# A change to a kernel

A Trainium2 kernel in raw Bass. Each change is traced through the code before it is run; then its result is given, and at the end why.

## The inputs

From the reference program:

~~~python
kernel_name = 'mk_flamingo_gated_d4_seqx_r8_5d793d'
~~~

The reference program's inputs, by name, type and shape:

~~~text
x: float32 [4, 256, 256]
ctx_2048: float32 [4, 256, 256]
g_xattn: float32 [4]
g_ffn: float32 [4]
L0_ffn_router_weight: float32 [8, 256]
L0_ffn_sh_gate: float32 [1024, 256]
L0_ffn_sh_up: float32 [1024, 256]
L0_ffn_sh_down: float32 [256, 1024]
L0_ffn_r_gate: float32 [128, 256]
L0_ffn_r_up: float32 [128, 256]
L0_ffn_r_down: float32 [256, 128]
L1_xattn_Wi: float32 [768, 16]
L1_xattn_bi: float32 [16]
L1_xattn_Wf: float32 [768, 16]
L1_xattn_bf: float32 [16]
L1_xattn_ln_scale: float32 [256]
L1_ffn_gate_w: float32 [8, 256]
L1_ffn_gate_proj: float32 [8, 176, 256]
L1_ffn_up_proj: float32 [8, 176, 256]
L1_ffn_down_proj: float32 [8, 256, 176]
L2_ffn_gate_w: float32 [8, 256]
L2_ffn_w1: float32 [8, 128, 256]
L2_ffn_w2: float32 [8, 256, 128]
L2_ffn_w3: float32 [8, 128, 256]
L2_ffn_ws1: float32 [128, 256]
L2_ffn_ws2: float32 [256, 128]
L2_ffn_ws3: float32 [128, 256]
L3_ffn_weight: float32 [256, 256]
L3_ffn_bias: float32 [256]
~~~

## The kernel

This version passes the check below. Parts that the changes do not touch are left out, as marked.

~~~python
from contextlib import ExitStack
import numpy as np
import concourse.bass as bass
from concourse import mybir
F32 = mybir.dt.float32
F32R = mybir.dt.float32r
BF16 = mybir.dt.bfloat16
I32 = mybir.dt.int32
ALU = mybir.AluOpType
ACT = mybir.ActivationFunctionType
X = mybir.AxisListType.X
P = 128
B, S, C = 4, 256, 256
NT = B * S // P
TB = S // P
KC = C // P
H, DH = 16, 16
PAIRS = H // 2
HV = 32
H3, D3 = 8, 32
E = 8
BLK = 3 * C
FFN_BLOCKS = (9, 11, 9)
FFN_FIRST = (0, 9, 20)
WBLOCKS = 29
EARLY, LATE = (4, 4, 1), 3
SECOND = (4, 4, 0)
WR = 4
# ... lines 29 to 36 stand in the diff
ROLES = ("q1", "q2", "k1", "k2", "q31", "q32", "k31", "k32", "m1", "m2", "n1", "n2")
C_OH = C_ROLE + len(ROLES)
C_HALF = C_OH + B * H
C_FIRST = C_HALF + 2
C_REP = C_FIRST
C_BD = C_REP + 4 * P
C_REV = C_BD + 8 * 17
C_ONE = C_REV + E
C_N = C_ONE + C
# ... lines 46 to 78 left out
    for part, expert in enumerate(([0] * P, [x // 176 for x in range(11 * P)], [x // P for x in range(8 * P)])):
        at = B_SEL + SEL_FIRST[part] * P
        g[:3 * E, at:at + len(expert)] = p[:3 * E, None] % E == np.array(expert)[None, :]
    return f, g
class Signal:
    def __init__(self, sem, name, known, step=1):
        self.sem, self.step, self.count = sem, step, 0
        self.known = known.setdefault(name, {})
        self.seen = {}
    def tick(self, *event):
        assert self.step > 1 or event not in self.seen, event
        self.count += self.step
        self.seen[event] = self.count
        self.known[event] = self.count
        return self.sem, self.step
    def at(self, *event):
        if self.known.get("checked") and event not in self.known:
            print("UNKNOWN", self.sem, event)
        return self.sem, self.known.get(event, 1)
    def last(self):
        return self.sem, self.count
def flamingo(nc, known, x_in, ctx_in, ctxT_in, k01_in, k3_in, wff_in, wr_in, wg_in, gb_in, g_in, lns_in,
             w3_in, b3_in, cf_in, cb_in, out, layers=8):
    with ExitStack() as stack:
# ... lines 103 to 114 left out
        rawk = sb("rawk", [P, 2, 2048])
# ... lines 116 to 119 left out
        tmpf = sb("tmpf", [P, 6, 512])
# ... lines 121 to 124 left out
        small = sb("small", [P, 992])
        nat = sb("nat", [P, TB, H, 17])
        stacks = sb("stacks", [P, 2, C], F32R)
        cf = sb("cf", [P, C_N])
# ... lines 129 to 137 left out
        lns = sb("lns", [P, C])
# ... lines 139 to 143 left out
        tw3 = sb("tw3", [P, NT, 3, E], BF16)
# ... lines 145 to 162 left out
        hm, sq = (rows[:, 2 * n:2 * n + 2, :] for n in range(2))
        vb = vaug[:].rearrange("p u t h d -> p (u t h d)").bitcast(BF16)
        vf = vaug[:].rearrange("p u t h d -> p (u t h d)")
# ... lines 166 to 199 left out
        items, bank_of = [], {}
        for part in range(3):
# ... lines 202 to 220 left out
        def _(sp):
# ... lines 222 to 232 left out
            sp.dma_start(cf[:, 0:C_FIRST], cf_in[:, 0:C_FIRST]).then_inc(*s_cf.tick("first"))
# ... lines 234 to 238 left out
            sp.dma_start(cf[:, C_FIRST:], cf_in[:, C_FIRST:]).then_inc(*s_small.tick(1))
# ... lines 240 to 264 left out
            sp.wait_ge(*s_out.last())
        @block.tensor
        def _(pe):
# ... lines 268 to 271 left out
            def transpose_queries(l, b, g, bank):
                pe.wait_ge(*(s.xrep_done.at(l, b) if l or b else s.xrep_first.at()))
                free(bank)
                for q in range(2):
                    for t in range(TB):
                        pair = 2 * g + q
                        src = xrep[:, t, 2 * pair:2 * pair + 2, :, :].rearrange("p h r d -> p (h r d)")
                        mm = pe.transpose(ps[:, bank, q * C + t * P:q * C + (t + 1) * P], src, ident)
                mm.then_inc(*s.pe_q.tick(l, b, g))
                bank_read[bank] = s.q_st.at(l, b, g)
# ... lines 282 to 380 left out
            def tokens_T(l, b, bank):
                pe.wait_ge(*s.xn_done.at(l, b))
                free(bank)
                for k in range(KC):
                    for t in range(TB):
                        mm = pe.transpose(ps[:, bank, k * S + t * P:k * S + (t + 1) * P],
                                          xn[:, b, t, k * P:(k + 1) * P], ident)
                mm.then_inc(*s.pe_xT.tick(l, b))
# ... lines 389 to 406 left out
            def feed_forward(part):
# ... lines 408 to 426 left out
                def hidden(i):
                    f, hh = items[part][i]
                    w = FFN_FIRST[part] + f
# ... lines 430 to 433 left out
                    for what, col, sig, reader in (("g", 0, s.pe_g, s.a1_done), ("u", 2 * P, s.pe_u, s.u_done)):
# ... lines 435 to 437 left out
                        for k in range(KC):
                            for wt, xt in ((whi, xTh), (wlo, xTh), (whi, xTl)):
                                mm = pe.matmul(ps[:, bank, :], wt[:, w % WR, col + k * P:col + (k + 1) * P],
                                               xt[:, k, hh * HALF:(hh + 1) * HALF], start=n == 0, stop=n == 5)
                                n += 1
                        mm.then_inc(*sig.tick(part, i))
                        bank_read[bank] = reader.at(part, i)
# ... lines 445 to 451 stand in the diff
                        mm = pe.transpose(ps[0:3 * E, bank, 0:S].bitcast(BF16)[:, t * P:(t + 1) * P],
                                          tw3[:, 4 * half + t, :, :].rearrange("p a e -> p (a e)"), identb)
# ... lines 454 to 456 left out
                def down(i):
                    f, hh = items[part][i]
                    w = FFN_FIRST[part] + f
                    pe.wait_ge(*s.h_lo.at(part, i))
                    for tt in range(4):
                        t = 4 * hh + tt
                        n = 0
                        for ht, wt in ((hhi, whi), (hlo, whi), (hhi, wlo)):
                            mm = pe.matmul(ps[:, t // 2, (t % 2) * C:(t % 2 + 1) * C],
                                           ht[:, i % 3, tt * P:(tt + 1) * P], wt[:, w % WR, 4 * P:BLK],
# ... lines 467 to 482 left out
            def attention1():
# ... lines 484 to 494 left out
                for b in range(B):
                    tokens_T(2, b, 4 + b)
# ... lines 497 to 500 left out
                        for kt in (0, 1):
                            mm = gate_products(b, which, kt, xT32, False, kt == 1)
# ... lines 503 to 508 stand in the diff
                    mm = pe.transpose(ps[:, 2, e * P:(e + 1) * P], tmpf[:, 0, e * P:(e + 1) * P], ident)
                mm.then_inc(*s.pe_E.tick())
# ... lines 511 to 563 left out
                def earlier(b):
# ... lines 565 to 568 left out
                                       kvbd[:, j * 136:(j + 1) * 136], start=j == 0, stop=True,
                                       skip_group_check=True)
                    mm.then_inc(*s.pe_hoff.tick(b))
# ... lines 572 to 578 stand in the diff
                for b in range(B):
                    pe.wait_ge(*s.vaug_done.at(2, b))
                    for pair in range(PAIRS + 2):
# ... lines 582 to 584 left out
                        if b == 0 and pair == 1:
                            pe.wait_ge(*s.wmx.at("diag"))
                            pe.matmul(ps[:, 7, P:P + 16], cf[0:16, C_ONE:C_ONE + P], wdiag, start=True,
# ... lines 588 to 600 left out
                            tokens_of(1, pair - PAIRS)
                    out_transposes(2, b, 3)
                if layers > 3:
# ... lines 604 to 610 stand in the diff
                        for t in range(TB):
                            mm = pe.transpose(ps[:, bank, :].bitcast(BF16)[:, k * S + t * P:k * S + (t + 1) * P],
                                              xqn[:, b % 2, t, k * P:(k + 1) * P], identb)
                    mm.then_inc(*s.pe_qT.tick(4, b))
# ... lines 615 to 617 left out
                    for t in range(TB):
# ... lines 619 to 624 left out
                        bank_read[bank] = s.x_done.at(4, b) if t else s.v_step.at("tile", b)
            def attention3():
# ... lines 627 to 638 left out
                def queries(b, g, bank):
                    pe.wait_ge(*s.xn_done.at(6, b))
                    free(bank)
                    for o in range(2):
                        h = 2 * g + o
                        j = h % 4
                        mm = pe.matmul(ps[:, bank, o * S:(o + 1) * S], cf[:, C_REP + j * P:C_REP + (j + 1) * P],
                                       xn[:, b, h // 4, :], start=True, stop=True)
                    mm.then_inc(*s.pe_q.tick(6, b, g))
                    bank_read[bank] = s.q_st.at(6, b, g)
# ... lines 649 to 719 left out
            def products3(b):
                pe.wait_ge(*s.q_done.at(7, b))
# ... lines 722 to 727 left out
                mm.then_inc(*s.pe_qT.tick(7, b))
# ... lines 729 to 737 left out
            pe.wait_ge(*s_cf.last())
# ... lines 739 to 755 left out
        def _(act):
            copy, exp, tanh = ACT.Copy, ACT.Exp, ACT.Tanh
            def act_op(out_, in_, func, tick, **kw):
                return nc.scalar.activation(out_, in_, func, **kw).then_inc(*tick)
# ... lines 760 to 764 left out
            def queries(l, b, g, bank, name):
                act.wait_ge(*s.pe_q.at(l, b, g))
                if g >= 2:
                    act.wait_ge(*s.q_st.at(l, b, g - 2))
                elif b:
                    act.wait_ge(*s.q_st.at(l, b - 1, 2 + g))
                act_op(qtmp[:, g % 2, :], ps[:, bank, :], copy, s.q_hi.tick(l, b, g), scale=role(name))
# ... lines 772 to 824 left out
            def tokens_T(l, b, dst, bank, sig):
                act.wait_ge(*s.pe_xT.at(l, b))
                act_op(dst[:, :, b * S:(b + 1) * S], ps[:, bank, :].rearrange("p (k s) -> p k s", k=KC), copy,
                       sig.tick(l, b))
# ... lines 829 to 834 left out
            def feed_forward(part):
                n = 2 * FFN_BLOCKS[part]
                def scaled(i):
# ... lines 838 to 840 left out
                def token_weights(i):
                    if part == 2 and i < n and scaled(i):
                        act.wait_ge(*s.pe_bc.at(part, i))
                        if i >= 2 and scaled(i - 2):
                            act.wait_ge(*s.u_done.at(part, i - 2))
                        act_op(tmpf[:, 4 + i % 2, :], ps[:, bank_of["bc", part, i], :], copy, s.bc_sb.tick(part, i))
                def half_tanh(i):
                    if part == 2 and scaled(i):
                        act.wait_ge(*s.a1_done.at(part, i))
                        src = tmpf[:, 2 + i % 2, :]
# ... lines 851 to 855 left out
                    act_op(tmpf[:, i % 2, :], src, tanh, s.th_done.tick(part, i), scale=0.5)
                def high(i):
                    act.wait_ge(*final(i))
# ... lines 859 to 873 stand in the diff
                for i in range(n):
# ... lines 875 to 882 stand in the diff
                        act_op(twT[0:3 * E, half * HALF:(half + 1) * HALF],
                               ps[0:3 * E, bank_of["tw", part, half], 0:S].bitcast(BF16), copy,
# ... lines 885 to 891 left out
                    if part == 1 and i in K3_ITEMS:
                        keys(3, K3_ITEMS.index(i), "k31")
                high(n - 1)
            def attention1():
# ... lines 896 to 901 stand in the diff
                act_op(rows[:, 2, :], rows[:, 2, :], ACT.Ln, s.a_step.tick("ln"), bias=1.0)
                act.wait_ge(*s.gate_done.at("ag"))
                act_op(stA, rows[:, 4, :], copy, s.a_step.tick("sa"), scale=role("m1"))
# ... lines 905 to 911 stand in the diff
                        i = b * PAIRS + pair
                        if pair < PAIRS:
# ... lines 914 to 916 left out
                            act_op(tmpf[:, i % 5 + 1, :], ps[:, 2 + pair % 2, :], exp, s.p_done.tick(2, b, pair))
                        if 6 <= pair < 10 and b + 1 < B:
                            queries(2, b + 1, pair - 6, 4 + pair % 2, "q1")
# ... lines 920 to 928 left out
            def natural(b, g):
                act.wait_ge(*s.pe_o.at(2, b, g))
                if b:
                    act.wait_ge(*s.v_step.at("nat", b - 1))
# ... lines 933 to 935 left out
            def attention2():
                for b in range(B):
                    act.wait_ge(*s.v_step.at("ix", b // 2))
# ... lines 939 to 942 left out
                    ins.then_inc(*s.a_step.tick("y", b))
                for b in range(B):
                    quantised(4, b)
            def quantised(l, b):
                act.wait_ge(*s.pe_qT.at(l, b))
# ... lines 948 to 977 left out
            act.wait_ge(*s_cf.last())
# ... lines 979 to 999 left out
        def _(pool):
            def rounded(dst, src, tick):
                return nc.gpsimd.tensor_scalar(dst, src, 1.0, 0.0, ALU.mult, ALU.add).then_inc(*tick)
            def rstd_of(l, b):
                pool.wait_ge(*s.v_step.at("ve", l, b))
                nc.gpsimd.tensor_tensor(rstd[:, b * TB:(b + 1) * TB], ve[:, b * TB:(b + 1) * TB],
                                        cf[:, C_HALF:C_HALF + 2], ALU.pow).then_inc(*s.rstd_done.tick(l, b))
            def values(l, b):
# ... lines 1008 to 1011 left out
                nc.gpsimd.tensor_scalar(vaug[:, b % 2, :, :, 0:DH],
                                        ctx[:, b * TB:(b + 1) * TB, :].rearrange("p t (h d) -> p t h d", h=H),
                                        1.0, 0.0, ALU.mult, ALU.add).then_inc(*s.vaug_done.tick(l, b))
            def clear_queries(l, u):
                zeros = qbd.bitcast(F32)
                pool.wait_ge(*s.g_step.last())
                nc.gpsimd.memset(zeros[0:64, u, 1::2, :], 0.0).then_inc(*s.g_step.tick("z", l, u))
# ... lines 1019 to 1039 stand in the diff
                if w >= WR:
                    old = w - WR
                    part = max(p for p in range(3) if FFN_FIRST[p] <= old)
                    pool.wait_ge(*s.pe_down.at(part, items[part].index((old - FFN_FIRST[part], 1))))
                rounded(whi[:, w % WR, :], raww[:, w % RR, :], s.w_hi.tick(w))
                pool.wait_ge(*s.w_hi.at(w))
                nc.gpsimd.tensor_tensor(wlo[:, w % WR, :], raww[:, w % RR, :], whi[:, w % WR, :].bitcast(F32),
# ... lines 1047 to 1052 stand in the diff
                        pool.wait_ge(*s.pe_down.at(part, i - 3))
                    nc.gpsimd.tensor_tensor(hlo[:, i % 3, :], tmpf[:, 2 + i % 2, :], hhi[:, i % 3, :].bitcast(F32),
# ... lines 1055 to 1065 stand in the diff
                following = 2 * part + 2
                if layers > following:
# ... lines 1068 to 1077 stand in the diff
            rstd_of(0, 1)
            clear_queries(0, 1)
            nc.gpsimd.memset(vaug[:], 0.0).then_inc(*s.g_step.tick("va"))
            pool.wait_ge(*s.g_step.at("va"))
            nc.gpsimd.memset(vaug[:, :, :, :, DH:DH + 1], 1.0).then_inc(*s.g_step.tick("one"))
            pool.wait_ge(*s_ctx.at())
            pool.wait_ge(*s.g_step.at("one"))
            values(0, 0)
            rstd_of(0, 2)
            values(0, 1)
            rstd_of(0, 3)
            nc.gpsimd.memset(twT[:], 0.0).then_inc(*s.g_step.tick("twT"))
            for w in range(WR - 1):
                split_weights(w)
# ... lines 1092 to 1098 left out
            if layers > 2:
# ... lines 1100 to 1104 left out
                for b in range(B):
# ... lines 1106 to 1109 left out
                    nc.gpsimd.tensor_tensor(ks.rearrange("p (h d) -> p h d", h=H),
                                            ctx[:, b * TB, :].rearrange("p (h d) -> p h d", h=H),
                                            En[:, 0, 32 * b:32 * b + H].unsqueeze(2).broadcast_to([P, H, DH]),
# ... lines 1113 to 1116 left out
                        head_rstd(b - 1)
                if layers == 3:
                    head_rstd(B - 1)
# ... lines 1120 to 1126 stand in the diff
            if layers > 5:
                feed_forward(2)
            if layers > 6:
                pass
            if layers > 7:
                for b in range(B):
                    rstd_of(7, b)
        @block.vector
        def _(dve):
            V = nc.vector
            AL = ALU
            def link(ins, *event):
                ins.then_inc(*s.v_step.tick(*(event or ("n", s.v_step.count))))
                dve.wait_ge(*s.v_step.last())
            def wait_last(sig):
                dve.wait_ge(*sig.last())
            def xt(b):
                return x[:, b * TB:(b + 1) * TB, :]
            def statistics(l, b):
                if l == 0:
                    dve.wait_ge(*sx[b].at())
                else:
                    dve.wait_ge(*s.x_done.at(l - 1, b))
                for t in range(b * TB, (b + 1) * TB):
                    ins = V.bn_stats(stats[:, t, :], x[:, t, :])
                    if t % TB == 0:
                        ins.then_inc(*s.v_step.tick("st", l, t))
                link(ins)
                for t in range(b * TB, (b + 1) * TB):
                    ins = V.bn_aggr(mv[:, t, :], stats[:, t, :])
                    if t % TB == 0:
                        ins.then_inc(*s.v_step.tick("mv", l, t))
                link(ins)
                V.tensor_scalar(ve[:, b * TB:(b + 1) * TB], mv[:, b * TB:(b + 1) * TB, 1], 1e-5, None,
                                AL.add).then_inc(*s.v_step.tick("ve", l, b))
            def normalise(l, b):
                dve.wait_ge(*s.rstd_done.at(l, b))
                if l in (3, 4, 6):
                    dve.wait_ge(*s.pe_xT.at(l - 1, b))
                if l == 7:
                    dve.wait_ge(*s.pe_q.at(6, b, 3))
                for t in range(TB):
                    tt = b * TB + t
                    ins = V.tensor_scalar(xn[:, b, t, :], x[:, tt, :], mv[:, tt, 0:1], rstd[:, tt:tt + 1],
                                          AL.subtract, AL.mult)
                    ins.then_inc(*(s.xn_done.tick(l, b) if t else s.v_step.tick("xn", l, b)))
            def replicate_first():
                dve.wait_ge(*s.rstd_done.at(0, 0))
                for t in range(TB):
# ... lines 1176 to 1178 left out
                    ins.then_inc(*(s.xrep_first.tick() if t else s.v_step.tick("xrep")))
# ... lines 1180 to 1183 left out
            def queries(l, b, g, bank):
                dve.wait_ge(*s.q_hi.at(l, b, g))
                if b >= 2:
                    dve.wait_ge(*(s.pe_b if l == 0 else s.pe_a).at(l, b - 2, 2 * g + 1))
                elif g == 0 and (l or b):
                    dve.wait_ge(*s.zeroed.at(l, b))
                for o in range(2):
                    rr = slice(64 * o, 64 * o + 64)
                    ins = V.scalar_tensor_tensor(
                        qbd[rr, b % 2, 4 * g + o:4 * g + 4:2, :], ps[rr, bank, :].rearrange("p (q s) -> p q s", q=2),
                        role("q2")[rr], qtmp[rr, g % 2, :].bitcast(F32).rearrange("p (q s) -> p q s", q=2),
                        AL.mult, AL.add)
                    ins.then_inc(*(s.q_st.tick(l, b, g) if o else s.v_step.tick("q", l, b, g)))
# ... lines 1197 to 1209 left out
            def both_rows(l, b, heads):
                wait_last(s.rowmax)
                V.tensor_copy(nm[:, b % 2, :, H:H + heads], nm[:, b % 2, :, 0:heads]).then_inc(*s.nm_done.tick(l, b))
            def outputs0(b, g):
# ... lines 1214 to 1225 left out
                if g < 3:
                    wait_last(s.v_step)
            def attention0():
# ... lines 1229 to 1242 left out
                for b in range(B):
                    for pair in range(PAIRS + 1):
# ... lines 1245 to 1267 left out
                        if layers > 1 and b == B - 1 and pair in (5, 7):
                            tokens_T(1, (pair - 5) // 2)
                if layers > 1:
                    read_logits(0, 0)
                if layers == 1:
                    outputs0(B - 1, 3)
            def tokens_T(l, b):
                dve.wait_ge(*s.xT_hi.at(l, b))
                V.tensor_tensor(xTl[:, :, b * S:(b + 1) * S], ps[:, bank_of["xT", (l - 1) // 2, b], :].rearrange("p (k s) -> p k s", k=KC),
                                xTh[:, :, b * S:(b + 1) * S].bitcast(F32), AL.subtract).then_inc(*s.xT_lo.tick(l, b))
            def cols(at, *shape):
                n = int(np.prod(shape))
                ap = small[:, at:at + n]
# ... lines 1281 to 1288 stand in the diff
                lg = ps[:, bank_of["lg", part, half], 0:64].rearrange("p (t e) -> p t e", t=4)
# ... lines 1290 to 1305 stand in the diff
                for n in range(2):
                    link(V.tensor_reduce(m[n], top, X, AL.max))
                    link(V.tensor_tensor(key, top, over_experts(m[n]), AL.is_equal))
                    link(V.tensor_tensor(key, key, rev, AL.mult))
                    link(V.tensor_reduce(kk, key, X, AL.max))
                    link(V.tensor_tensor(oh[n], rev, over_experts(kk), AL.is_equal))
                    if n == 0:
                        link(V.scalar_tensor_tensor(v2, oh[0], -3e38, v, AL.mult, AL.add))
                        top = v2
# ... lines 1315 to 1322 stand in the diff
                if part == 0:
                    link(V.memset(tw, 0.0))
                    link(V.tensor_tensor(tw[:, :, 0], r, er, AL.add))
                else:
                    link(V.tensor_tensor(u, oh[0], over_experts(r), AL.mult))
                    link(V.tensor_tensor(key, oh[1], over_experts(er), AL.mult))
                    link(V.tensor_tensor(tw, u, key, AL.add))
# ... lines 1330 to 1336 stand in the diff
                                apply_absolute_value=True).then_inc(*s.wmx.tick("max"))
            def quantise_context(c, step):
                src = ctxT[:].rearrange("p k (g c) -> p (k g) c", c=P)[:, 4 * c:4 * c + 4, :]
                if step == 0:
                    link(V.tensor_tensor(wqy.rearrange("p (g c) -> p g c", g=4), src,
                                         winv[:, 4 * c:4 * c + 4].unsqueeze(2).broadcast_to([P, 4, P]), AL.mult))
                elif step == 1:
                    link(V.tensor_scalar(wqm.bitcast(I32), wqy.bitcast(I32), 0x7F800000, None, AL.bitwise_and))
# ... lines 1345 to 1347 left out
                else:
                    V.tensor_tensor(wqT.rearrange("p k s -> p (k s)")[:, c * 512:(c + 1) * 512], wqy, wqm,
                                    AL.subtract).then_inc(*s.wq_done.tick(c))
                    wait_last(s.wq_done)
            def quantise_weights(step):
                w_max, wsc, w_inv = small[:, 928:930], small[:, 930:932], small[:, 932:934]
                if step == 0:
                    dve.wait_ge(*s_b3.last())
# ... lines 1356 to 1365 left out
            def feed_forward(part):
# ... lines 1367 to 1373 left out
                def scaled(i):
# ... lines 1375 to 1383 left out
                def hidden(i):
# ... lines 1385 to 1402 left out
                    if scaled(i):
# ... lines 1404 to 1407 left out
                if part == 2:
                    tokens_T(l, 0)
# ... lines 1410 to 1438 stand in the diff
                    if part == 2:
                        ahead = i < n and scaled(i) and scaled(i - 1)
# ... lines 1441 to 1459 left out
                for half in range(2):
# ... lines 1461 to 1463 left out
                    if layers > l + 1:
                        statistics(l + 1, 2 * half)
                        statistics(l + 1, 2 * half + 1)
                        normalise(l + 1, 2 * half)
                        normalise(l + 1, 2 * half + 1)
                    if layers > 4 and part == 1:
                        token_ranges(half)
            def attention1():
                ig, fb, e, F, a, g = (rows[:, n, :] for n in range(6))
                dve.wait_ge(*s.pe_gate.at())
                link(V.memset(small[:, 960:992], -0.5))
                link(V.tensor_scalar(ig, ps[:, 0, 0:S], gb[:, 0:1], None, AL.add))
                V.tensor_scalar(fb, ps[:, 1, 0:S], gb[:, 1:2], None, AL.add).then_inc(*s.gate_done.tick("rows"))
# ... lines 1477 to 1482 stand in the diff
                link(V.tensor_tensor(a, ig, F, AL.subtract))
                V.tensor_tensor_scan(g, cf[:, C_ONE:C_ONE + S], a, a[:, 0:1], AL.mult, AL.max).then_inc(
                    *s.v_step.tick("g"))
                wait_last(s.v_step)
                E_ = tmpf[:, 0, :]
                V.tensor_scalar(E_[:, 0:P], a[:, 0:P], g[:, P - 1:P], None, AL.subtract).then_inc(*s.gate_done.tick("ag"))
                link(V.tensor_scalar(E_[:, P:2 * P], g[:, P:S], g[:, P - 1:P], -1.0, AL.subtract, AL.mult))
                V.scalar_tensor_tensor(E_[:, S:2 * S], F, -1.0, g, AL.mult, AL.subtract).then_inc(*s.gate_done.tick("E"))
                dve.wait_ge(*s.a_step.at("sg"))
# ... lines 1492 to 1499 stand in the diff
                    *s.wmx.tick("diag"))
                for b in range(B):
                    for pair in range(PAIRS + 2):
# ... lines 1503 to 1523 left out
                        if pair == 6:
                            dve.wait_ge(*s.pe_hoff.at(b))
                            V.tensor_scalar(hoff, ps[:, 5, 0:272], DH ** -0.5, None, AL.mult).then_inc(
                                *s.v_step.tick("off", b))
                            wait_last(s.v_step)
                            h3 = hoff.rearrange("p (h d) -> p h d", h=H)
                            link(V.tensor_tensor(h3, h3, En[:, 1, 32 * b:32 * b + H].unsqueeze(2).broadcast_to([P, H, 17]),
                                                 AL.mult))
                        if 6 <= pair < 10 and b + 1 < B:
                            queries(2, b + 1, pair - 6, 4 + pair % 2)
# ... lines 1534 to 1537 left out
                        if b and pair == 3:
                            centre1(b - 1)
                        if b and pair == 5:
# ... lines 1541 to 1549 stand in the diff
                if layers > 3:
                    read_logits(1, 0)
                if layers == 3:
# ... lines 1553 to 1556 left out
                    finish1(B - 1)
            den = small[:, 864:896].rearrange("p (t h) -> p t h", t=TB)
            h4 = hm.rearrange("p t (h d) -> p t h d", h=H)
            def normalisers1(b):
# ... lines 1561 to 1563 left out
                total = nat[:, :, :, DH]
                link(V.scalar_tensor_tensor(den, total, -1.0, total, AL.mult, AL.max))
                link(V.tensor_tensor(den, den, En[:, 2:4, 32 * b:32 * b + H], AL.max))
                link(V.tensor_scalar(den, den, 1e-6, None, AL.add))
                link(V.reciprocal(den, den))
            def divide1(b):
                link(V.tensor_tensor(h4, nat[:, :, :, 0:DH], den.unsqueeze(3).broadcast_to([P, TB, H, DH]), AL.mult),
                     "nat", b)
            def centre1(b):
                link(V.tensor_reduce(den, h4, X, AL.add))
                link(V.tensor_scalar(den, den, 1.0 / DH, None, AL.mult))
                link(V.tensor_tensor(h4, h4, den.unsqueeze(3).broadcast_to([P, TB, H, DH]), AL.subtract))
            def variance1(b):
                s4 = sq.rearrange("p t (h d) -> p t h d", h=H)
                link(V.tensor_tensor(s4, h4, h4, AL.mult))
                var = small[:, 800:832].rearrange("p (t h) -> p t h", t=TB)
                link(V.tensor_reduce(var, s4, X, AL.add))
# ... lines 1581 to 1589 stand in the diff
                    link(V.tensor_tensor(scales2(b).rearrange("p (t k n) -> p t k n", t=TB, k=KC),
                                         token_scale[:, 4 * b:4 * b + 4].rearrange("p (t k) -> p t k", t=TB).unsqueeze(3).broadcast_to(
                                             [P, TB, KC, 2]),
# ... lines 1593 to 1607 stand in the diff
                        V.tensor_tensor(xqn[:, b % 2, :, :].rearrange("p t c -> p (t c)"), y, m, AL.subtract).then_inc(
                            *s.q_done.tick(b))
                        wait_last(s.q_done)
                    if b:
                        add2(b - 1)
                    if b >= 2 and layers > 5:
                        normalise(5, b - 2)
                add2(B - 1)
                if layers > 5:
                    normalise(5, B - 2)
                    normalise(5, B - 1)
            token_scale = small[:, 16:32]
            def token_ranges(half):
                cut = slice(8 * half, 8 * half + 8)
                ax, ix = small[:, 0:16][:, cut], small[:, 32:48][:, cut]
                wait_last(s.xn_done)
                for b in (2 * half, 2 * half + 1):
                    ins = V.tensor_reduce(small[:, 4 * b:4 * b + 4], xn[:, b, :, :].rearrange("p t (k c) -> p (t k) c", k=KC),
                                          X, AL.max, apply_absolute_value=True)
                    ins.then_inc(*s.v_step.tick("ax", b))
                wait_last(s.v_step)
# ... lines 1629 to 1634 left out
            def add2(b):
                cs = scales2(b)
                for t in range(TB):
                    dve.wait_ge(*s.pe_b.at(4, b, t))
                    bank = (b * TB + t) % 4
                    for k in range(KC):
                        for n in range(2):
# ... lines 1642 to 1645 left out
                            if k and n:
                                ins.then_inc(*(s.x_done.tick(4, b) if t else s.v_step.tick("tile", b)))
                            else:
                                ins.then_inc(*s.v_step.tick("add2", b, t, k, n))
                                if k == 0 and n == 1:
                                    wait_last(s.v_step)
                if layers > 5:
                    statistics(5, b)
            def attention3():
# ... lines 1655 to 1668 left out
                def outputs3(b, q):
# ... lines 1670 to 1678 left out
                    if q == 0:
                        wait_last(s.v_step)
# ... lines 1681 to 1724 left out
            def quantise_tokens(b):
# ... lines 1726 to 1734 left out
                if b >= 2:
                    dve.wait_ge(*s.pe_qT.at(7, b - 2))
                to_int8(xqn[:, b % 2, :, :].rearrange("p t c -> p (t c)"), y).then_inc(*s.q_done.tick(7, b))
# ... lines 1738 to 1751 left out
            dve.wait_ge(*s_cf.last())
# ... lines 1753 to 1756 left out
            link(V.tensor_copy(ohb[:], cf[:, C_OH:C_OH + H]), "oh")
            dve.wait_ge(*s_small.last())
# ... lines 1759 to 1777 left out
def kernel(x, ctx_2048, g_xattn, g_ffn, L0_ffn_router_weight, L0_ffn_sh_gate, L0_ffn_sh_up, L0_ffn_sh_down,
# ... lines 1779 to 1810 left out
    cf, cb = constants()
# ... lines 1812 to 1835 left out
~~~

## The check

Each version is built for the chip and then run in the instruction-level simulator with its race detector on. The run must end, and the outputs must be finite and agree with the reference within bounds. A version can fail by a data race, a semaphore race, a deadlock, NaN or inf, wrong values, a read of memory that it has not written, or a refusal by the build. The simulator fills memory that was never written with NaN and refuses most reads of bytes that still belong to an earlier tile.

## Change 1, to the kernel above

~~~diff
--- before.py
+++ after.py
@@ -29,8 +29,8 @@
 RR = 3
 HALF = 512
 NEG = -1e30
-ROUTING_ITEMS = ((8, 9), (0, 4), (1, 2))
-POOL_BATCH = 2
+ROUTING = ({8: (0, 8)}, {0: (0, 4), 4: (4, 4)}, {1: (0, 8)})
+POOL_BATCHES = (1, 2)
 K3_ITEMS = (9, 11, 18, 20)
 C_ID = 0
 C_ROLE = 128
@@ -445,7 +445,7 @@
                     if part < 2:
                         token_weights(i)
                 def weights_T(half):
-                    pe.wait_ge(*s.tw_done.at(part, half))
+                    pe.wait_ge(*s.tw_done.at(part, half if part == 1 else 0))
                     bank = bank_of["tw", part, half]
                     free(bank)
                     for t in range(4):
@@ -503,6 +503,8 @@
                 mm.then_inc(*s.pe_gate.tick())
                 for bank in (0, 1):
                     bank_read[bank] = s.gate_done.at("rows")
+                for g in range(2):
+                    transpose_queries(2, 0, g, 4 + g)
                 pe.wait_ge(*s.gate_done.at("E"))
                 free(2)
                 for e in range(4):
@@ -572,7 +574,7 @@
                     bank_read[5] = s.v_step.at("off", b)
                 for bank in (3, 6, 7):
                     free(bank)
-                for g in range(PAIRS // 2):
+                for g in range(2, PAIRS // 2):
                     transpose_queries(2, 0, g, 4 + g % 2)
                 pe.wait_ge(*s.wmx.at("max"))
                 pe.transpose(ps[0:16, 7, 0:P], wmax, ident).then_inc(*s.pe_wmax.tick())
@@ -604,7 +606,7 @@
                     logits(1, 0)
             def attention2():
                 for b in range(B):
-                    pe.wait_ge(*(s.q_pool.at() if b == POOL_BATCH else s.q_done.at(b)))
+                    pe.wait_ge(*(s.q_pool if b in POOL_BATCHES else s.q_done).at(b))
                     bank = 6 + b % 2
                     free(bank)
                     for k in range(KC):
@@ -859,15 +861,15 @@
                     if i >= 3:
                         act.wait_ge(*s.pe_down.at(part, i - 3))
                     act_op(hhi[:, i % 3, :], tmpf[:, 2 + i % 2, :], copy, s.h_hi.tick(part, i))
-                def routing(half):
+                def routing(t, count):
                     if part < 2:
-                        act.wait_ge(*s.v_step.at("e2", part, half))
-                        act_op(small[:, 400 + 4 * half:404 + 4 * half], small[:, 392 + 4 * half:396 + 4 * half], exp,
-                               s.a_step.tick("e2", part, half))
+                        act.wait_ge(*s.v_step.at("e2", part, t))
+                        act_op(small[:, 400 + t:400 + t + count], small[:, 392 + t:392 + t + count], exp,
+                               s.a_step.tick("e2", part, t))
                     else:
-                        act.wait_ge(*s.v_step.at("neg", part, half))
-                        at = 64 + 32 * half
-                        act_op(small[:, at:at + 32], small[:, at:at + 32], exp, s.a_step.tick("neg", part, half))
+                        act.wait_ge(*s.v_step.at("neg", part, t))
+                        cut = small[:, 64 + E * t:64 + E * (t + count)]
+                        act_op(cut, cut, exp, s.a_step.tick("neg", part, t))
                 if part == 2:
                     tokens_of(part, 0)
                     tokens_of(part, 1)
@@ -875,8 +877,8 @@
                     if i == SECOND[part]:
                         tokens_of(part, 2)
                         tokens_of(part, 3)
-                    if i in ROUTING_ITEMS[part]:
-                        routing(ROUTING_ITEMS[part].index(i))
+                    if i in ROUTING[part]:
+                        routing(*ROUTING[part][i])
                     if new_half(part, i):
                         half = items[part][i][1]
                         act.wait_ge(*s.pe_tw.at(part, half))
@@ -896,6 +898,8 @@
                 for b in range(B):
                     tokens_T(2, b, xT32, 4 + b, s.xT_hi)
                 replicate(2, 0)
+                for g in range(2):
+                    queries(2, 0, g, 4 + g, "q1")
                 act.wait_ge(*s.gate_done.at("abs"))
                 act_op(rows[:, 2, :], rows[:, 2, :], exp, s.a_step.tick("e"))
                 act.wait_ge(*s.a_step.at("e"))
@@ -905,7 +909,7 @@
                 act_op(stG, rows[:, 5, :], copy, s.a_step.tick("sg"), scale=role("n1"))
                 act.wait_ge(*s.pe_E.at())
                 act_op(rows[:, 6:8, :].rearrange("p a s -> p (a s)"), ps[:, 2, :], exp, s.E_done.tick())
-                for g in range(PAIRS // 2):
+                for g in range(2, PAIRS // 2):
                     queries(2, 0, g, 4 + g % 2, "q1")
                 for b in range(B):
                     for pair in range(PAIRS + 2):
@@ -1019,21 +1023,28 @@
                 pool.wait_ge(*s.g_step.last())
                 nc.gpsimd.memset(zeros[64:P, u, 0::2, :], 0.0).then_inc(*s.zeroed.tick(l, u))
                 pool.wait_ge(*s.zeroed.last())
-            def quantise_batch(b):
-                y, m = tmpf[:, b, :], tmpf[:, 5, :]
-                pool.wait_ge(*s.v_step.at("powers"))
-                nc.gpsimd.tensor_scalar(m, m, 2.0 ** -6, 1.5 * 2.0 ** 20, ALU.max, ALU.mult).then_inc(*s.g_step.tick("m"))
+            def round_tokens(b):
+                y, m = tmpf[:, b, :], tmpf[:, 3 + b, :]
+                pool.wait_ge(*s.v_step.at("powers", b))
+                nc.gpsimd.tensor_tensor(y, y, m, ALU.add).then_inc(*s.g_step.tick("y", b))
                 pool.wait_ge(*s.g_step.last())
-                nc.gpsimd.tensor_tensor(y, y, m, ALU.add).then_inc(*s.g_step.tick("y"))
-                pool.wait_ge(*s.g_step.last())
-                pool.wait_ge(*s.pe_qT.at(4, b - 2))
+                if b >= 2:
+                    pool.wait_ge(*s.pe_qT.at(4, b - 2))
                 nc.gpsimd.tensor_tensor(xqn[:, b % 2, :, :].rearrange("p t c -> p (t c)"), y, m,
-                                        ALU.subtract).then_inc(*s.q_pool.tick())
+                                        ALU.subtract).then_inc(*s.q_pool.tick(b))
             def head_rstd(b):
                 pool.wait_ge(*s.v_step.at("var", b))
+                heads = hm.rearrange("p t (h d) -> p t h d", h=H)
+                rs = small[:, 832:864].rearrange("p (t h) -> p t h", t=TB)
                 nc.gpsimd.tensor_tensor(small[:, 832:864], small[:, 800:832], small[:, 960:992],
-                                        ALU.pow).then_inc(*s.var_done.tick(b))
-                if layers > 3 and b < B - 1:
+                                        ALU.pow).then_inc(*s.g_step.tick("pow", b))
+                pool.wait_ge(*s.g_step.last())
+                nc.gpsimd.tensor_tensor(heads, heads, rs.unsqueeze(3).broadcast_to([P, TB, H, DH]),
+                                        ALU.mult).then_inc(*s.g_step.tick("scaled", b))
+                pool.wait_ge(*s.g_step.last())
+                nc.gpsimd.tensor_tensor(hm, hm, lns[:].unsqueeze(1).broadcast_to([P, TB, C]),
+                                        ALU.mult).then_inc(*s.var_done.tick(b))
+                if layers > 3 and b < B - 2:
                     rstd_of(3, b)
             def split_weights(w):
                 pool.wait_ge(*s_wraw[w % RR].at(w))
@@ -1047,6 +1058,7 @@
                                         ALU.subtract).then_inc(*s.w_lo.tick(w))
             def feed_forward(part):
                 n = 2 * FFN_BLOCKS[part]
+                split_weights(FFN_FIRST[part] + WR - 1)
                 for i in range(n):
                     pool.wait_ge(*s.h_hi.at(part, i))
                     if i >= 3:
@@ -1055,11 +1067,9 @@
                                             ALU.subtract).then_inc(*s.h_lo.tick(part, i))
                     if part == 1 and i == 0:
                         head_rstd(B - 1)
-                    if part == 1 and i == 1:
-                        rstd_of(3, B - 1)
-                    if i == 0:
-                        split_weights(FFN_FIRST[part] + WR - 1)
-                    if i >= 2 and items[part][i - 2][1] == 1:
+                    if part == 1 and i in (1, 2):
+                        rstd_of(3, B - 3 + i)
+                    if 2 <= i < n - 1 and items[part][i - 2][1] == 1:
                         w = FFN_FIRST[part] + items[part][i - 2][0] + WR
                         if w < WBLOCKS:
                             split_weights(w)
@@ -1068,10 +1078,12 @@
                     rstd_of(following, 0)
                     rstd_of(following, 1)
                 if part < 2:
-                    split_weights(FFN_FIRST[part + 1] + WR - 2)
+                    split_weights(FFN_FIRST[part + 1] + WR - 3)
                 if layers > following:
                     rstd_of(following, 2)
                     rstd_of(following, 3)
+                if part < 2:
+                    split_weights(FFN_FIRST[part + 1] + WR - 2)
             nc.gpsimd.memset(mT[:], 0.0).then_inc(*s.g_step.tick("mT"))
             pool.wait_ge(*s_cf.last())
             rstd_of(0, 0)
@@ -1120,7 +1132,8 @@
             if layers > 3:
                 feed_forward(1)
             if layers > 4:
-                quantise_batch(POOL_BATCH)
+                for b in POOL_BATCHES:
+                    round_tokens(b)
             if layers > 5:
                 for b in range(B):
                     rstd_of(5, b)
@@ -1281,8 +1294,6 @@
                 if len(shape) == 2:
                     ap = ap.rearrange("p (t e) -> p t e", t=shape[0])
                 return ap
-            def over_experts(ap):
-                return ap.unsqueeze(2).broadcast_to([P, 4, E])
             def read_logits(part, half):
                 dve.wait_ge(*s.pe_lg.at(part, half))
                 v, u = cols(32 * half, 4, E), cols(64 + 32 * half, 4, E)
@@ -1290,16 +1301,17 @@
                 link(V.tensor_copy(u, lg[:, :, E:2 * E]))
                 V.tensor_tensor(v, lg[:, :, 0:E], u, AL.add).then_inc(*s.lg_read.tick(part, half))
                 wait_last(s.lg_read)
-            def routing(part, half):
-                v, u, key = (cols(c + 32 * half, 4, E) for c in (0, 64, 128))
-                oh = (cols(192 + 32 * half, 4, E), cols(320 + 32 * half, 4, E))
-                v2, m = cols(256 + 32 * half, 4, E), (cols(384 + 4 * half, 4), cols(416 + 4 * half, 4))
-                kk, d, e2, r, er = (cols(c + 4 * half, 4) for c in (408, 392, 400, 424, 432))
-                tw, tw3h = cols(448 + 32 * half, 4, E), tw3[:, 4 * half:4 * half + 4, :, :]
-                rev = cf[:, C_REV:C_REV + E].unsqueeze(1).broadcast_to([P, 4, E])
+            def routing(part, t, count):
+                v, u, key, *oh = (cols(c + E * t, count, E) for c in (0, 64, 128, 192, 320))
+                v2, m = cols(256 + E * t, count, E), (cols(384 + t, count), cols(416 + t, count))
+                kk, d, e2, r, er = (cols(c + t, count) for c in (408, 392, 400, 424, 432))
+                tw, tw3h = cols(448 + E * t, count, E), tw3[:, t:t + count, :, :]
+                rev = cf[:, C_REV:C_REV + E].unsqueeze(1).broadcast_to([P, count, E])
+                def over_experts(ap):
+                    return ap.unsqueeze(2).broadcast_to([P, count, E])
                 if part == 2:
-                    link(V.tensor_scalar(u, v, -1.0, 88.0, AL.mult, AL.min), "neg", part, half)
-                    dve.wait_ge(*s.a_step.at("neg", part, half))
+                    link(V.tensor_scalar(u, v, -1.0, 88.0, AL.mult, AL.min), "neg", part, t)
+                    dve.wait_ge(*s.a_step.at("neg", part, t))
                     link(V.tensor_scalar(u, u, 1.0, None, AL.add))
                     link(V.reciprocal(v, u))
                 top = v
@@ -1315,8 +1327,8 @@
                 if part == 2:
                     r, er = m
                 else:
-                    link(V.tensor_tensor(d, m[1], m[0], AL.subtract), "e2", part, half)
-                    dve.wait_ge(*s.a_step.at("e2", part, half))
+                    link(V.tensor_tensor(d, m[1], m[0], AL.subtract), "e2", part, t)
+                    dve.wait_ge(*s.a_step.at("e2", part, t))
                     link(V.tensor_scalar(er, e2, 1.0, None, AL.add))
                     link(V.reciprocal(r, er))
                     link(V.tensor_tensor(er, e2, r, AL.mult))
@@ -1330,7 +1342,7 @@
                 link(V.tensor_copy(tw3h[:, :, 0, :], tw))
                 link(V.tensor_tensor(tw, tw, tw3h[:, :, 0, :], AL.subtract))
                 link(V.tensor_copy(tw3h[:, :, 1, :], tw))
-                V.tensor_tensor(tw3h[:, :, 2, :], tw, tw3h[:, :, 1, :], AL.subtract).then_inc(*s.tw_done.tick(part, half))
+                V.tensor_tensor(tw3h[:, :, 2, :], tw, tw3h[:, :, 1, :], AL.subtract).then_inc(*s.tw_done.tick(part, t // 4))
             def context_maxima():
                 dve.wait_ge(*s_ctxT.at())
                 V.tensor_reduce(wmax, ctxT[:].rearrange("p k (g c) -> p (k g) c", c=P), X, AL.max,
@@ -1410,29 +1422,33 @@
                     tokens_T(l, 1)
                     read_logits(part, 0)
                 for i in range(n + (part == 2)):
-                    if i == SECOND[part]:
-                        tokens_T(l, 2)
-                        tokens_T(l, 3)
-                        read_logits(part, 1)
-                    if i in ROUTING_ITEMS[part]:
-                        routing(part, ROUTING_ITEMS[part].index(i))
                     if part == 0 and i == 0:
                         outputs0(B - 1, 3)
                         statistics(1, B - 1)
                     if part == 0 and i == 1:
                         normalise(1, B - 1)
                     if part == 1 and i == 0:
-                        normalise(3, B - 2)
+                        routing(part, *ROUTING[part][0])
+                        finish1(B - 2)
                         normalisers1(B - 1)
                         divide1(B - 1)
                     if part == 1 and i == 1:
                         centre1(B - 1)
                         variance1(B - 1)
                     if part == 1 and i == 2:
+                        statistics(3, B - 2)
+                    if part == 1 and i == 3:
                         finish1(B - 1)
                         statistics(3, B - 1)
-                    if part == 1 and i == 3:
+                        normalise(3, B - 2)
+                    if part == 1 and i == 4:
                         normalise(3, B - 1)
+                    if i == SECOND[part]:
+                        tokens_T(l, 2)
+                        tokens_T(l, 3)
+                        read_logits(part, 1)
+                    if i and i in ROUTING[part]:
+                        routing(part, *ROUTING[part][i])
                     if i == n - 1 and part < 2:
                         add(0)
                         add(1)
@@ -1477,6 +1493,8 @@
                 wait_last(s.gate_done)
                 V.scalar_tensor_tensor(e, fb, -1.0, fb, AL.mult, AL.min).then_inc(*s.gate_done.tick("abs"))
                 link(V.tensor_scalar(F, fb, 0.0, None, AL.min))
+                for pairs in range(2):
+                    queries(2, 0, pairs, 4 + pairs)
                 dve.wait_ge(*s.a_step.at("ln"))
                 link(V.tensor_tensor(fb, F, e, AL.subtract))
                 link(V.tensor_tensor_scan(F, cf[:, C_ONE:C_ONE + S], fb, 0.0, AL.mult, AL.add))
@@ -1492,8 +1510,8 @@
                 link(V.scalar_tensor_tensor(stA, a, role("m2"), stA.bitcast(F32), AL.mult, AL.add))
                 V.scalar_tensor_tensor(stG, g, role("n2"), stG.bitcast(F32), AL.mult, AL.add).then_inc(
                     *s.gate_done.tick("stacks"))
-                for g in range(PAIRS // 2):
-                    queries(2, 0, g, 4 + g % 2)
+                for pairs in range(2, PAIRS // 2):
+                    queries(2, 0, pairs, 4 + pairs % 2)
                 dve.wait_ge(*s.pe_wmax.at())
                 link(V.tensor_reduce(small[0:16, 576:577], ps[0:16, 7, 0:P], X, AL.max))
                 V.tensor_scalar(wdiag, ident[0:16, 0:16], small[0:16, 576:577], None, AL.mult).then_inc(
@@ -1541,9 +1559,9 @@
                             variance1(b - 1)
                         if layers > 3 and b == B - 1 and pair >= PAIRS:
                             tokens_T(3, pair - PAIRS)
-                        if b and pair == 8:
+                        if b and pair == 8 and (b < B - 1 or layers == 3):
                             finish1(b - 1)
-                        if layers > 3 and b and pair == 9:
+                        if layers > 3 and 1 <= b < B - 1 and pair == 9:
                             statistics(3, b - 1)
                         if layers > 3 and b >= 2 and pair == 0:
                             normalise(3, b - 2)
@@ -1581,9 +1599,6 @@
                 link(V.tensor_scalar(var, var, 1.0 / DH, 1e-6, AL.mult, AL.add), "var", b)
             def finish1(b):
                 dve.wait_ge(*s.var_done.at(b))
-                rs = small[:, 832:864].rearrange("p (t h) -> p t h", t=TB)
-                link(V.tensor_tensor(h4, h4, rs.unsqueeze(3).broadcast_to([P, TB, H, DH]), AL.mult))
-                link(V.tensor_tensor(hm, hm, lns[:].unsqueeze(1).broadcast_to([P, TB, C]), AL.mult))
                 V.scalar_tensor_tensor(xt(b), hm, tg[:, 1:2], xt(b), AL.mult, AL.add).then_inc(*s.x_done.tick(2, b))
             def attention2():
                 for b in range(B):
@@ -1593,15 +1608,11 @@
                                          wscale.rearrange("p (k g) -> p k g", k=KC)[:, :, 2 * b:2 * b + 2].unsqueeze(
                                              1).broadcast_to([P, TB, KC, 2]), AL.mult))
                 for b in range(B):
-                    y, m = tmpf[:, b, :], tmpf[:, 4, :]
-                    if b == POOL_BATCH - 1:
-                        dve.wait_ge(*s.a_step.at("y", POOL_BATCH))
-                        V.tensor_scalar(tmpf[:, 5, :].bitcast(I32), tmpf[:, POOL_BATCH, :].bitcast(I32), 0x7F800000, None,
-                                        AL.bitwise_and).then_inc(*s.v_step.tick("powers"))
-                    if b != POOL_BATCH:
-                        dve.wait_ge(*s.a_step.at("y", b))
-                        link(V.tensor_scalar(m.bitcast(I32), y.bitcast(I32), 0x7F800000, None, AL.bitwise_and))
-                        link(V.tensor_scalar(m, m, 2.0 ** -6, 1.5 * 2.0 ** 20, AL.max, AL.mult))
+                    y, m = tmpf[:, b, :], tmpf[:, 3 + b, :] if b in POOL_BATCHES else vf[:, 0:512]
+                    dve.wait_ge(*s.a_step.at("y", b))
+                    link(V.tensor_scalar(m.bitcast(I32), y.bitcast(I32), 0x7F800000, None, AL.bitwise_and))
+                    link(V.tensor_scalar(m, m, 2.0 ** -6, 1.5 * 2.0 ** 20, AL.max, AL.mult), "powers", b)
+                    if b not in POOL_BATCHES:
                         link(V.tensor_tensor(y, y, m, AL.add))
                         if b >= 2:
                             dve.wait_ge(*s.pe_qT.at(4, b - 2))
~~~

### Trace

1. Hunks in order.
 - Constants: `ROUTING` maps an item to (first tile, count); `POOL_BATCHES = (1, 2)`.
 - PE `weights_T`: waits `tw_done` at half 0 except in part 1.
 - PE attention1: query transposes g=0,1 (banks 4, 5) move ahead of the wait for "E"; the later loop becomes range(2, 4). ACT and DVE match, with DVE's loop variable renamed `pairs`.
 - PE attention2: waits `q_pool.at(b)` for b=1,2.
 - ACT/DVE `routing(t, count)`: columns of `small`, slots of `tw3`.
 - Pool `round_tokens`: tmpf 1,2 (y), tmpf 4,5 (m), xqn.
 - Pool `head_rstd`: takes over two multiplies on `hm`, reads `lns`; `rstd_of(3,b)` only for b<2.
 - Pool FFN: weight splits reordered; `rstd_of(3,2)` and `(3,3)` at items 1, 2.
 - DVE part 1: finish, statistics and normalise of batches 2, 3 reordered; the SECOND block moves lower.
 - DVE attention2: `m` for b=0,3 in `vf[:, 0:512]`.

2. Routing columns. With t=0, count=8: v 0–63, u 64–127, key 128–191, oh 192–255 and 320–383, v2 256–319, m 384–391 and 416–423, d 392–399, e2 400–407, kk 408–415, r 424–431, er 432–439, tw 448–511. None overlap. With t=4, count=4 the starts equal the old half 1 (32*1, 4*1). `rev` and `over_experts` now take `count`, and `*oh` gives a two-entry list. ACT's exp covers 400+t.. and 64+8t.., the same ranges. Event names agree: ("e2", part, t), ("neg", part, t).

3. Are the `tw_done` events all ticked? Part 0: `t // 4` = 0 once. Part 1: t=0 and t=4 give halves 0, 1. Part 2: once, half 0. PE's `half if part == 1 else 0` names exactly these. In part 0 the routing at item 8 follows `read_logits(0, 1)` at item 4; in part 2 item 1 follows item 0. No wait lacks its producer.

4. Early queries. PE after `pe_gate` waits `xrep_done.at(2,0)`, which ACT's `replicate(2, 0)` gives before its own `queries`; `free(bank)` on 4 and 5 waits for the earlier reader. ACT g=0,1, b=0 waits only `pe_q`. DVE has ticked gate "rows" and "abs" and then waits `q_hi`. ACT then needs "abs", already ticked. Does a cycle arise through "ln"? DVE asks for "ln" only after these queries, and ACT's part of them needs nothing from DVE beyond earlier ticks. Closed.
 PE's later g=2,3 free banks 4, 5 on `q_st(2,0,0)` and `(2,0,1)`, now issued earlier by DVE. The PSUM page's bank rule is met: `q_hi` orders ACT's read before DVE's, and `q_st` orders PE's next write.

5. DVE `queries(2,0,0)` waits `zeroed.at(2,0)`, now before "E". Does Pool clear before it waits for En? The lines at 1100–1104 are left out; they stand ahead of the `for b in range(B)` loop that reads En. What is printed shows no cycle. The name `g` in attention1 is the `rows[:, 5]` view used by the later scan; `pairs` leaves it intact.

6. Pool `head_rstd`. `var` is ticked after `variance1`'s last link, so the writes of hm by DVE are complete. Pow, multiply and multiply are separated by `g_step.last()` waits, which the GPSIMD page asks for only across cores; here every partition is a core's own. The broadcasts [P,2,16,16] and [P,2,256] match. `var_done` rides on the last multiply, and `finish1` waits on it before reading hm. `lns` was read by DVE in `finish1` with no DMA wait there, so DVE's wait stands elsewhere; Pool inherits it through "var" if it precedes that tick.

7. Batch 2's hm lives longer: `finish1(2)` moves to part 1 item 0. The next writer is `divide1(B - 1)`, printed two lines after it. Pool's `head_rstd(2)` waits var(2), from pair 5 of batch 3, so `var_done(2)` is on its way. With layers == 3 the condition at pair 8 keeps the old place.

8. Deadlock in part 1, followed through.
 - DVE item 0: routing(0,4), finish1(2), divide1(3), hidden(0). Item 1: variance1(3). Pool item 0: hlo(0), then head_rstd(3) waits var(3) from DVE item 1, which asks nothing of Pool beyond var_done(2).
 - DVE item 2: statistics(3,2). Pool item 1: hlo(1), `B - 3 + i` = 2, waits ve(3,2). Met.
 - DVE item 3: finish1(3) waits var_done(3) (Pool item 0), statistics(3,3), normalise(3,2) waits Pool item 1. Met.
 - DVE item 4: normalise(3,3) waits Pool item 2 (b=3), whose ve comes from DVE item 3. Met.
 - tokens_T(3,2), (3,3) and read_logits(1,1) follow. ACT does its tokens at item 4 also. PE's exact place for its tokens is left out; `EARLY` 4 agrees with item 4. `rstd_of(3,1)` in Pool's attention1 waits statistics at pair 9 of batch 2, still issued.

9. Weight splits. Start: w=0,1,2; part 0 start: 3. The old loop, the end split 11 and the next start 12 passed, which together with `Signal.tick`'s assertion against a second tick implies the old loop reached exactly w=10 (f=6), the one at index 15 or earlier. The new bound `i < n - 1` drops index 15 and the end adds w=10. These agree if index 15 is (6,1), as a tail of `LATE` = 3 half-1 items gives; the item builder is left out. Part 1: index 19 is (8,1), w=21, added at the end as 20+4-3. Part 2: w<29 stops at f=4, far from the end. Split 12 waits pe_down of (8,1) in part 0, finished by then; raww slots keep ascending order.

10. attention2. `m` for b=1,2 is tmpf 4, 5, clear of y slots 0–3. DVE writes it twice, linked, and "powers", b releases Pool, which waits between its add and subtract. xqn[:,0] for b=2 waits pe_qT(4,0); DVE's b=3 waits pe_qT(4,1).
 DVE b=2: powers(2), then add2(1) needs q_pool(1), which needs powers(1) only; normalise(5,0) needs `rstd_of(5,0)`, behind round_tokens(2), whose powers(2) is already issued. No cycle.

11. `vf[:, 0:512]` is written before read (bitwise_and first). Its earlier readers, PE's attention1 products, precede the nat copies that DVE consumed in divide1(3). Whether vaug holds anything live at layer 4 is not printed; b=0 and b=3 reuse it in order on DVE. m is 1.5 times a power of two, so the arithmetic is unchanged.

12. Weighing: no printed line closes a cycle, leaves an event unticked or overlaps storage. Open risks rest on unseen lines: Pool's clear before En, the item tail, the contents of vaug. The riskiest new access is Pool's in-place multiply of hm, closed by `dve.wait_ge(*s.var_done.at(b))` ahead of `finish1`'s read and `divide1` after it. The forecast is a pass.

Verdict before the run: it passes the check (chance of passing: 75 in 100).

### Result

The version passed the check.

## Why change 1 passed

A near version failed with a data race:

~~~text
RaceCondition: Single-core race (core 0)
WRITE(rawk) without proper synchronization with prior op WRITE(rawk) which is Pool instruction #92, but this WRITE is only synchronized with Pool instructions through #89.
Prior Instruction I-5855 :  PL TensorTensor wait:S[g_step]>=13 out=[dt.float32@rawk_set+2048:[[4096, 128], [1, 512]]] in=[dt.float32@rawk_set+2048:[[4096, 128], [1, 512]], dt.float32@lns_set:[[256, 128], [0, 2], [1, 256]]] op=AluOpType.mult  update:S[var_done]++1
[cut]
~~~

From that version to this one:

~~~diff
--- before.py
+++ after.py
@@ -1430,8 +1430,8 @@
                     if part == 1 and i == 0:
                         routing(part, *ROUTING[part][0])
+                        finish1(B - 2)
                         normalisers1(B - 1)
                         divide1(B - 1)
                     if part == 1 and i == 1:
-                        finish1(B - 2)
                         centre1(B - 1)
                         variance1(B - 1)
~~~

The easiest place to break is `hm`. Its last two multiplies moved from DVE's `finish1` to Pool's `head_rstd`, so batch 2's `hm` is now in use on another engine when DVE starts batch 3. `divide1(B - 1)` overwrites the same bytes through `h4`.

What keeps it right is `finish1(B - 2)` placed ahead of `normalisers1(B - 1)` and `divide1(B - 1)`. Its first line, `dve.wait_ge(*s.var_done.at(b))`, holds DVE until Pool's final multiply of batch 2 is complete.

The near version runs `finish1(B - 2)` one item later, after `divide1(B - 1)`. Its message names prior Pool instruction I-5855, a `mult` that reads `lns_set`, writes `rawk_set+2048` and updates `var_done`. That is the last multiply of `head_rstd`. The unordered WRITE knows Pool only through #89, while the prior instruction is #92. The WRITE's own line is cut, so it is likely `divide1(B - 1)`, and the batch likely 2.

The rule comes from the code and the message: engines are ordered only by semaphores, as the Trainium skill's architecture page also states. Before the change the multiplies stood in `finish1` on DVE, linked by waits, so `divide1` on that engine followed them.

On a chip. No chip run of this version is shown, and a pass in the simulator leaves that open.

The trace in hindsight. The forecast was right. Step 7 decided it: it found that `hm` of batch 2 lives longer, named `divide1(B - 1)` as the next writer and placed `finish1(2)` before it. Step 12 named the same access and the same wait, and the near version's message confirms both.

Recounted: splits 10 and 11 end part 0 and 12 opens part 1; 21 and 22 end part 1.

Steps 5, 9 and 11 rested partly on left-out lines: Pool's clear of the queries before En, the tail of `items`, and the contents of `vaug`. In the simulator the pass settles these for this version; the lines themselves remain unseen.

To carry over. When a change moves the last in-place operations on a reused buffer to another engine, find the next writer of that buffer and check that the wait for those operations stands before it in the writer's own program, not only before the next reader.
